# A change to a kernel

A Trainium2 kernel in raw Bass. Each change is traced through the code before it is run; then its result is given, and at the end why.

## The inputs

From the reference program:

~~~python
kernel_name = 'mk_adaln_ffn_d4_seqx_r8_b45e89'
~~~

The reference program's inputs, by name, type and shape:

~~~text
x: float32 [4, 256, 256]
fside_BxSxS_0: float32 [4, 256, 256]
cond_512: float32 [4, 64]
L0_cond_w: float32 [256]
L0_cond_u: float32 [256]
L0_ffn_gate_w: float32 [32, 256]
L0_ffn_gate_bias: float32 [32]
L0_ffn_fc1_w: float32 [128, 256]
L0_ffn_fc2_w: float32 [256, 128]
L0_ffn_w1: float32 [32, 128, 128]
L0_ffn_w2: float32 [32, 128, 128]
L0_ffn_shared_up_w: float32 [512, 256]
L0_ffn_shared_down_w: float32 [256, 512]
L1_cond_w: float32 [256]
L1_cond_u: float32 [256]
L1_ffn_W1: float32 [1024, 256]
L1_ffn_B1: float32 [1024]
L1_ffn_W2: float32 [256, 1024]
L1_ffn_B2: float32 [256]
L2_cond_w: float32 [256]
L2_cond_u: float32 [256]
L2_ffn_gate_weight: float32 [8, 256]
L2_ffn_gate_up_proj: float32 [8, 1024, 256]
L2_ffn_down_proj: float32 [8, 256, 512]
L3_cond_w: float32 [256]
L3_cond_u: float32 [256]
L3_ffn_w1: float32 [1024, 256]
L3_ffn_w2: float32 [1024, 256]
L3_ffn_w3: float32 [256, 1024]
~~~

## The kernel

This version passes the check below. Parts that the changes do not touch are left out, as marked.

~~~python
from contextlib import ExitStack
import concourse.bass as bass
from concourse import mybir
F32 = mybir.dt.float32
F32R = mybir.dt.float32r
BF16 = mybir.dt.bfloat16
F16 = mybir.dt.float16
I32 = mybir.dt.int32
ALU = mybir.AluOpType
ACT = mybir.ActivationFunctionType
AX = mybir.AxisListType
P = 128
B, S, C = 4, 256, 256
TOK = B * S
NT = TOK // P
KC = C // P
NBLK = B * KC
HALF = TOK // 2
TH = NT // 2
LAT = INTER = 128
E0, G0 = 32, 4
EG = E0 // G0
SH = 512
HID = 1024
E2, I2 = 8, 512
TOP2 = 2
# ... lines 27 to 32 stand in the diff
ROUND = 12582912.0
Q = 127.0
ROUTED_SCALE = 2.5
ROUTED = {"mk": 2, "lsub": 3, "slab": 4, "rows": 5, "dest": 6, "weights": 8}
TILES = {"": 0, "3": NT}
SUMMED = {"place": 1, "rows": 2, "dest": 3}
LOGITS = {"up": [1, 2, 4, 5], "back": [3, 6]}
TURNED = {"cond": [1, 2, 3, 6], "logit": [4, 5, 7, 8], "slab": 8}
def wait(eng, sem, value):
    if value > 0:
        eng.wait_ge(sem, value)
def build(nc, x_d, kt_d, te_d, w_d, u_d, sm_d, gbias_d, down_d, fc2_d, w1_d, w2_d,
          q1_d, q1b_d, q2_d, q2b_d, rt_d, gu_d, dn_d, t1_d, t2_d, t3_d, cond_d, y_d, cw_d, out_d):
    with ExitStack() as ctx:
        sems = {}
        def sem(name):
            if name not in sems:
                sems[name] = ctx.enter_context(nc.semaphore(name))
            return sems[name]
        cursor = [-(-nc.sbuf_base // 32) * 32]
        def sb(name, shape, dt=F32):
            size = 2 if dt in (BF16, F16) else 4
            for n in shape[1:]:
                size *= n
            t = nc.alloc_sbuf_tensor_at(name, shape, dt, offset=cursor[0])
            cursor[0] += -(-size // 32) * 32
            return t
        ident = sb("ident", [P, P])
        x = sb("x", [P, NT, C])
        kT = sb("kT", [P, NBLK, S])
        ekk = sb("ekk", [P, NBLK, 2, S])
        GT = sb("GT", [P, 2, NBLK, S])
        eu = sb("eu", [P, 2, 2, S])
        fw = sb("fw", [P, 2, 2, S])
        bw = sb("bw", [P, 2, 2, S])
# ... lines 68 to 86 left out
        te = sb("te", [P, B, 64])
        wl = sb("wl", [P, 4, KC])
        ul = sb("ul", [P, 4, KC])
        dec = sb("dec", [P, 4, B, KC])
        ubk = sb("ubk", [P, 4, B, KC])
        tfb = sb("tfb", [P, 4, B])
# ... lines 93 to 134 left out
        gu = sb("gu", [P, RING, KC, 2 * I2])
        dn = sb("dn", [P, RING, I2 // P, C])
        region2 = cursor[0]
        cursor[0] = region
        gy = sb("gy", [P, B, 2, 2, C])
# ... lines 140 to 144 left out
        sl = sb("sl", [P, 2, I2])
        hm = sb("hm", [P, 2, I2])
        hT2 = sb("hT2", [P, 2, I2 // P, P])
# ... lines 148 to 156 left out
        qT = sb("qT", [P, 2, KC, P], BF16)
        xp = sb("xp", [P, 2, HID])
        gl = sb("gl", [P, 3, HID])
        q2T = sb("q2T", [P, 2, HID // P, P], BF16)
        junk = sb("junk", [P, HID])
        cursor[0] = max(cursor[0], slot_end)
        xb = sb("xb", [P, RING, C])
        yb = sb("yb", [P, 2, C])
        rtraw = sb("rtraw", [P, KC, E2])
        lgs = sb("lgs", [P, NT, E2])
        r2 = sb("r2", [P, 10, NT, E2])
        slots = sb("slots", [P, 5, 2, NT])
        nblk = sb("nblk", [P, 6, E2])
        ahead = sb("ahead", [P, E2])
        owner_f = sb("owner_f", [P, 1])
        owner_i = sb("owner_i", [P, 1], I32)
        row_f = sb("row_f", [P, 4, NBW])
        row_i = sb("row_i", [P, NBW], I32)
        dest_i = sb("dest_i", [P, NBW], I32)
        cw2p = sb("cw2p", [P, 2, NT])
        ends.append(cursor[0])
        cursor[0] = max(ends)
        region3 = cursor[0]
        q1raw = sb("q1raw", [P, KC, HID])
        q2raw = sb("q2raw", [P, HID // P, C])
        q1w = sb("q1w", [P, KC, HID], BF16)
        q2w = sb("q2w", [P, HID // P, C], BF16)
        cursor[0] = region3
        traw = sb("traw", [P, KC * HID])
        tw = sb("tw", [P, 3, KC * HID], BF16)
        assert max(cursor[0], region3 + 24 * 1024) <= nc.sbuf_usable_end
        bank = [ctx.enter_context(nc.psum_tensor(f"bank{i}", [P, 512], F32)) for i in range(8)]
        def one(ap, spec, **kw):
            return ap.rearrange(spec, **kw)
        DONE = [NBLK, 3 * NBLK, 3 * NBLK, 4 * NBLK]
# ... lines 192 to 198 stand in the diff
            return bank[(4, 7)[d]][:, 0:S]
        def first_euk(n):
            return GT[:, 1, n, :]
        def cond_bank(n):
            return bank[(2, 3, 5, 6)[n % 4]]
        def cond2_bank(b):
            return bank[(4, 0, 1, 2)[b]]
        def xb_bank(b):
            return bank[5][:, 0:C]
        def total_bank(b):
            return bank[2 * (b % 2) + 1][:, 0:1]
        def y_bank(b):
            return bank[6][:, 0:C]
        def hidden_bank(half):
            return bank[(4, 7)[half]][:, 0:2 * P]
# ... lines 214 to 220 stand in the diff
        def cwT():
            return sm_raw[0:E0, :, :].rearrange("p k n -> p (k n)")[:, 0:TOK]
        def y_sorted(k, b):
            first_row = k * TOK + 2 * P * b
            return y_d[first_row:first_row + 2 * P, :].rearrange("(t p) c -> p t c", p=P)
        block = ctx.enter_context(nc.Block())
        @block.sync
        def _(sp):
            for b in range(B):
                sp.dma_start(kT[:, 2 * b:2 * b + 2, :], kt_d[:, 2 * b:2 * b + 2, :]).then_inc(sem(f"kT_in{b}"), 16)
                if b == 0:
                    for dst, src in ((te, te_d), (wl, w_d), (ul, u_d)):
                        sp.dma_start(dst[:], src).then_inc(sem("small_in"), 16)
            for b in range(2):
                sp.dma_start(x[:, TH * b:TH * b + TH, :], x_d[:, TH * b:TH * b + TH, :]).then_inc(sem(f"x_in{b}"), 16)
            sp.dma_start(sm_raw[:], sm_d).then_inc(sem("sm_in"), 16)
            sp.dma_start(gbias[:], gbias_d).then_inc(sem("l0_in"), 16)
            sp.dma_start(downw[:], down_d).then_inc(sem("l0_in"), 16)
            sp.dma_start(fc2w[:], fc2_d).then_inc(sem("l0_in"), 16)
            for dst, src in ((q1raw, q1_d), (q2raw, q2_d)):
                sp.dma_start(dst[:], src).then_inc(sem("q_in"), 16)
            for dst, src in ((b1bc, q1b_d), (b2bc, q2b_d)):
                sp.dma_start(dst[:], src).then_inc(sem("qb_in"), 16)
            def expert_w1(eg):
                wait(sp, sem("w1_split"), eg - 1)
                sp.dma_start(w1raw[:, eg % 2, :], w1_d[:, eg, :]).then_inc(sem(f"w1_in{eg % 2}"), 16)
            def expert_w2(eg):
                wait(sp, sem("y_done"), 8 * eg - 8)
                sp.dma_start(w2raw[:, eg % 2, :, :], w2_d[:, eg, :, :]).then_inc(sem(f"w2_in{eg % 2}"), 16)
            for eg in range(2):
                expert_w1(eg)
                expert_w2(eg)
            sp.wait_ge(sem("score_ready"), 3)
            sp.dma_start(cw_d, cwT()).then_inc(sem("rows_out"), 16)
            sp.wait_ge(sem("rows_out"), 16)
            sp.wait_ge(sem("sz_ready"), 8)
            for e in range(E0):
                if e % 4 == 0 and 2 <= e // 4 + 1 < EG:
                    expert_w1(e // 4 + 1)
                if e % 4 == 0 and e >= 8:
# ... lines 261 to 282 stand in the diff
                sp.dma_start(dn[:, b % RING, :, :], dn_d[bass.ds(e, 1), :, :, :].rearrange("o p k n -> p (o k) n")
# ... lines 284 to 295 stand in the diff
                up_weights(b)
                down_weights(b)
                if b in (8, 14):
                    ternary_in((1, 8, 14).index(b))
            sp.wait_ge(sem("y_out0"), 16 * ((NB + 1) // 2))
            sp.wait_ge(sem("y_out1"), 16 * (NB // 2))
            for b in range(B):
                sp.dma_start(gy[:, b, 0, :, :], y_sorted(0, b)).then_inc(sem(f"gy_in{b}"), 16)
            for t in range(NT):
                sp.wait_ge(sem("x4_ready"), t + 1)
                sp.dma_start(out_d[:, t, :], x[:, t, :]).then_inc(sem("out_done"), 16)
            sp.wait_ge(sem("out_done"), 16 * NT)
        @block.gpsimd
        def _(pool):
            def wait_alone(name, value):
                wait(pool, sem(name), value)
            pool.memset(ident[:], 0.0).then_inc(sem("consts"), 1)
            pool.memset(low4[:], 1.0).then_inc(sem("consts"), 1)
            pool.memset(low8[:], 1.0).then_inc(sem("consts"), 1)
            pool.memset(bw[:], 0.0).then_inc(sem("consts"), 1)
            pool.memset(below[:], 1.0).then_inc(sem("route_consts"), 1)
            pool.memset(every[:], 1.0).then_inc(sem("route_consts"), 1)
            pool.memset(ones8[:], 1.0).then_inc(sem("route_consts"), 1)
            pool.memset(ones[:], 1.0).then_inc(sem("route_consts"), 1)
            pool.memset(mk[:], 0.0).then_inc(sem("route_consts"), 1)
            pool.wait_ge(sem("consts"), 3)
            pool.affine_select(out=ident[:], in_=ident[:], compare_op=ALU.not_equal, fill=1.0, base=0,
                               pattern=[[-1, P]], channel_multiplier=1).then_inc(sem("ident_ready"), 1)
            for low, n in ((low4, G0), (low8, E2)):
                pool.affine_select(out=low[:], in_=low[:], compare_op=ALU.is_gt, fill=0.0, base=0,
                                   pattern=[[1, n], [-1, n]], channel_multiplier=0).then_inc(sem("consts"), 1)
            def route_consts():
                kw = dict(allow_small_or_imprecise_dtypes=True)
                pool.wait_ge(sem("route_consts"), 5)
# ... lines 330 to 371 left out
            for b in range(1, B):
# ... lines 373 to 388 left out
            for q in range(2 * EG):
# ... lines 390 to 399 left out
                if q in (13, 15):
                    o = (q - 13) // 2
                    pool.wait_ge(sem("q_round"), o + 1)
                    pool.tensor_scalar((q1w, q2w)[o][:], (q1raw, q2raw)[o][:], -ROUND, 1.0, ALU.add, ALU.mult
                                       ).then_inc(sem("q_quant"), 1)
# ... lines 405 to 419 left out
            def ternary_write(m):
                pool.wait_ge(sem("t_clipped"), m + 1)
                pool.tensor_scalar(tw[:, m, :], traw[:], -ROUND, 1.0, ALU.add, ALU.mult).then_inc(sem("t_quant"), 1)
            def gather_block(b):
                wait(pool, sem("xbt_ready"), b - RING + 1)
                pool.indirect_dma_start(xb[:, b % RING, :], None, cond_d,
                                        bass.IndirectOffsetOnAxis(ap=row_i[:, b:b + 1], axis=0)
                                        ).then_inc(sem(f"xb_in{b % RING}"), 16)
            def scatter_block(b):
                pool.wait_ge(sem("y_ready"), b + 1)
                pool.indirect_dma_start(y_d, bass.IndirectOffsetOnAxis(ap=dest_i[:, b:b + 1], axis=0), yb[:, b % 2, :], None
# ... lines 431 to 451 left out
            pool.wait_ge(sem("rows_out"), 16 * B + 16)
            for b in range(RING):
# ... lines 454 to 456 left out
            for b in range(NB):
                if b + RING < NB:
                    gather_block(b + RING)
# ... lines 460 to 513 left out
        def _(act):
# ... lines 515 to 521 left out
            def load_table(i, func):
                act.activation(table[:, i:i + 1], wl[:, 0, 0:1], func)
# ... lines 524 to 532 left out
            def sigmoid_x(l, halves=(0, 1)):
                for s in halves:
                    if l == 0:
                        act.wait_ge(sem(f"x_in{s}"), 16)
                    elif l == 1:
                        act.wait_ge(sem("x1_ready"), 2 * s + 2)
# ... lines 539 to 547 left out
            def sigmoid_pair(l, b):
                if l == 2:
                    act.wait_ge(sem("x2_ready"), 2 * b + 2)
# ... lines 551 to 571 left out
            for b in range(B):
# ... lines 573 to 589 left out
            load_table(0, ACT.Sigmoid)
# ... lines 591 to 608 left out
            load_table(4, ACT.Exp)
# ... lines 610 to 613 left out
                act.wait_ge(sem("gate_ready"), s + 2)
                act.activation(cwT()[:, HALF * s:HALF * s + HALF], bank[4 + s][0:E0, :], ACT.Copy).then_inc(sem("score_ready"), 1)
            wkv_exp(NBLK + 2, 0)
            for u in range(1, UNITS):
                if u + 1 < UNITS:
                    expert_relu(u + 1)
                expert_square(u)
                if u % 4 == 0 and u // 4 + 2 < 2 * EG:
                    wkv_exp(NBLK + u // 4 + 2, u // 4 % 2)
                if u == UNITS - 3:
                    latent_copy(0)
            load_table(5, ACT.Sigmoid)
            sigmoid_x(1, (0,))
            latent_copy(1)
            def l1_first(t):
                p = t % 2
                act.wait_ge(sem("q1t_ready"), t + 1)
                wait(act, sem("m1_ready"), t - 1)
                act.activation(qT[:, p, :, :], bank[4][:, 0:C], ACT.Copy, bias=-ROUND).then_inc(sem("q1T_ready"), 1)
            def l1_gelu(t):
                p = t % 2
                wait(act, sem("q2t_ready"), 2 * t - 4)
                act.wait_ge(sem("pre_ready"), t + 1)
                act.activation(gl[:, t % 3, :], xp[:, p, :], ACT.Gelu_apprx_tanh).then_inc(sem("gelu_ready"), 1)
            def l1_quant(t):
                p = t % 3
                act.wait_ge(sem("q2_scale"), t + 1)
                act.activation(gl[:, p, :], gl[:, p, :], ACT.Copy, bias=ROUND, scale=pt[:, 2, p:p + 1]
                               ).then_inc(sem("q2_ready"), 1)
            def l1_second(t, tag=""):
                p = t % 2
                wait(act, sem("m2_ready"), TILES[tag] + t - 1)
                for h in range(2):
                    act.wait_ge(sem("q2t_ready"), 2 * (TILES[tag] + t) + h + 1)
                    act.activation(q2T[:, p, 4 * h:4 * h + 4, :], bank[5 + h][:], ACT.Copy, bias=-ROUND
# ... lines 649 to 656 stand in the diff
            l1_first(3)
            for t in range(NT):
                if t < NT - 1:
                    l1_quant(t)
                if t + 2 < NT:
# ... lines 662 to 670 stand in the diff
            sigmoid_pair(2, 1)
            def cond_turned(b):
                act.wait_ge(sem("c2t_ready"), b + 1)
                act.activation(cT2[:, :, 2 * P * b:2 * P * b + 2 * P], cond2_bank(b)[:], ACT.Copy).then_inc(sem("cT2_ready"), 1)
            def logits_copy(b):
                act.wait_ge(sem("lT_ready"), LOGITS["up"][b])
                act.activation(lT[:, 2 * P * b:2 * P * b + 2 * P], bank[5 + b % 2][0:E2, 0:2 * P], ACT.Copy).then_inc(sem("cT2_ready"), 1)
            sigmoid_pair(2, 2)
            cond_turned(0)
            sigmoid_pair(2, 3)
            cond_turned(1)
            cond_turned(2)
            logits_copy(0)
            logits_copy(1)
            cond_turned(3)
            logits_copy(2)
            logits_copy(3)
            act.wait_ge(sem("kup3_ready"), NBLK)
            act.activation(euk3[:], euk3[:], ACT.Exp).then_inc(sem("euk3_ready"), 1)
            act.wait_ge(sem("routed"), ROUTED["lsub"])
            act.activation(r2[:, 1, :, :], r2[:, 1, :, :], ACT.Exp).then_inc(sem("lexp_ready"), 1)
            act.wait_ge(sem("owner_step"), 1)
            act.activation(ahead[:, 0:E2 - 1], starts[:, 1, 1:E2], ACT.Sign, scale=-1.0, bias=part_no[:, 0:1],
                           accum_out=owner_f[:, 0:1]).then_inc(sem("owner_step"), 1)
            act.wait_ge(sem("owner_step"), 2)
            act.activation(owner_i[:], owner_f[:], ACT.Copy, scale=0.5, bias=0.5 * (E2 - 1)).then_inc(sem("owner_step"), 1)
            act.wait_ge(sem("routed"), ROUTED["slab"])
            for t in range(NT):
                act.activation(slab_val[:].rearrange("p (k t) j -> p k t j", k=2)[:, :, t, :],
                               slab_of[:].rearrange("p (k t) j -> p k t j", k=2)[:, :, t, :], ACT.Copy, scale=token_no[:, t:t + 1]
                               ).then_inc(sem("cT2_ready"), 1)
            load_table(2, ACT.Silu)
            def block_turned(b):
                act.wait_ge(sem("xbt_ready"), b + 1)
                wait(act, sem("up_done"), b - 1)
# ... lines 706 to 730 left out
            load_table(0, ACT.Sigmoid)
            act.wait_ge(sem("y_out0"), 16 * ((NB + 1) // 2))
            act.wait_ge(sem("y_out1"), 16 * (NB // 2))
            for b in range(B):
                act.dma_start(gy[:, b, 1, :, :], y_sorted(1, b)).then_inc(sem(f"gy_in{b}"), 16)
            def pair_square(b):
                act.wait_ge(sem("cond_ready"), 12 + b + 1)
# ... lines 738 to 768 left out
            load_table(3, ACT.Silu)
            for t in range(-2, NT):
# ... lines 771 to 783 left out
                if t >= 0:
                    l1_second(t, "3")
        @block.vector
        def _(dve):
# ... lines 788 to 805 left out
            lbk, per_b = [P, 4, B, KC], tfb[:].rearrange("p i (o b q) -> p i o b q", o=1, q=1)
# ... lines 807 to 848 left out
            def make_cond(l, b):
# ... lines 850 to 855 left out
                dve.scalar_tensor_tensor(out=cond[:, 2 * b:2 * b + 2, :], in0=gain_bank(l, b)[:].rearrange("p (t c) -> p t c", t=2),
                                         scalar=tfb[:, 3, b:b + 1], in1=cond[:, 2 * b:2 * b + 2, :],
                                         op0=ALU.mult, op1=ALU.mult).then_inc(sem("cond_ready"), 1)
# ... lines 859 to 991 left out
            def add_routed(v):
                dve.wait_ge(sem("fo_ready"), v + 1)
                dve.tensor_tensor(x[:, 2 * v:2 * v + 2, :], latent_bank(v)[:].rearrange("p (t c) -> p t c", t=2),
                                  x[:, 2 * v:2 * v + 2, :], ALU.add).then_inc(sem("x1_ready"), 1)
# ... lines 996 to 1031 left out
            def row_scales(s):
                t = slice(TH * s, TH * s + TH)
                dve.wait_ge(sem("cond_ready"), 6 + 2 * s)
# ... lines 1035 to 1047 left out
            def l1_scales(t):
                p = t % 3
                wait(dve, sem("q2_ready"), t - 2)
                wait(dve, sem("x2_ready"), t - 2)
                dve.wait_ge(sem("gelu_ready"), t + 1)
                chain(dve.tensor_reduce(pt[:, 0, p:p + 1], gl[:, p, :], AX.X, ALU.max, apply_absolute_value=True))
                chain(dve.reciprocal(pt[:, 1, p:p + 1], pt[:, 0, p:p + 1]))
                dve.tensor_scalar(pt[:, 3, p:p + 1], pt[:, 0, p:p + 1], ws[:, 5:6], None, ALU.mult)
                dve.tensor_scalar(pt[:, 2, p:p + 1], pt[:, 1, p:p + 1], Q, None, ALU.mult).then_inc(sem("q2_scale"), 1)
            def l1_out(t):
                dve.wait_ge(sem("m2_ready"), t + 1)
                dve.wait_ge(sem("xb_ready"), t + 1)
                dve.scalar_tensor_tensor(out=x[:, t, :], in0=bank[7][:, 0:C], scalar=pt[:, 3, t % 3:t % 3 + 1],
                                         in1=x[:, t, :], op0=ALU.mult, op1=ALU.add).then_inc(sem("x2_ready"), 1)
            dve.wait_ge(sem("qb_in"), 32)
            make_cond(1, 0)
            make_cond(1, 1)
            row_scales(0)
            add_routed(2)
            add_routed(3)
            gain_reciprocal(3 * NBLK - 1, 1)
            gain_out(3 * NBLK - 1, 2, NBLK - 1, 1)
            l1_pre(0)
            make_cond(1, 2)
            make_cond(1, 3)
            l1_pre(1)
            row_scales(1)
            l1_scales(0)
            l1_pre(2)
            for t in range(NT):
                if t + 1 < NT:
                    l1_scales(t + 1)
                if t + 3 < NT:
                    l1_pre(t + 3)
                if t >= 1:
                    l1_out(t - 1)
                if t == NT - 2:
# ... lines 1085 to 1093 stand in the diff
            def per_token(i):
                return r2[:, i, :, 0:1].to_broadcast([P, NT, E2])
            dve.wait_ge(sem("route_consts"), 15)
            sq = [r2c[:, i, :, :].rearrange("p t (g h) -> p t g h", g=E2) for i in range(2)]
            for s in range(2):
                t = slice(TH * s, TH * s + TH)
                dve.wait_ge(sem("lT_ready"), LOGITS["back"][s])
                chain(dve.tensor_copy(lgs[:, t, :], lg[s]))
                ranks(lgs[:, t, :], low8, E2, sq[0][:, t, :, :], sq[1][:, t, :, :], r2[:, 5, t, :], TH)
                dve.tensor_scalar(mk[:, TH * s + 1:TH * s + TH + 1, :], r2[:, 5, t, :], float(TOP2), None, ALU.is_lt
                                  ).then_inc(sem("routed"), 1)
            chain(dve.tensor_reduce(r2[:, 0, :, 0:1], lgs[:], AX.X, ALU.max))
            dve.tensor_tensor(r2[:, 1, :, :], lgs[:], per_token(0), ALU.subtract).then_inc(sem("routed"), 1)
            place = bank[6][:, 0:NT * E2].rearrange("p (t e) -> p t e", e=E2)
            total = bank[6][:, NT * E2:(NT + 1) * E2]
            dve.wait_ge(sem("routed"), ROUTED["mk"])
            dve.wait_ge(sem("summed"), SUMMED["place"])
            steps = r2c[:, 0, 0, :].rearrange("p (e j) -> p e j", j=E2)
            chain(dve.tensor_tensor(steps, total.rearrange("p (e o) -> p e o", o=1).to_broadcast([P, E2, E2]),
                                    edge[:].rearrange("p (o j) -> p o j", o=1).to_broadcast([P, E2, E2]), ALU.is_gt))
            chain(dve.tensor_reduce(starts[:, 0, 1:E2 + 1], steps, AX.X, ALU.add))
            dve.tensor_tensor_scan(starts[:, 1, :], ones[:, 0:E2 + 1], starts[:, 0, :], 0.0, ALU.mult, ALU.add).then_inc(sem("owner_step"), 1)
            dve.wait_ge(sem("owner_step"), 1)
            first_of = starts[:, 1, 0:E2].rearrange("p (o e) -> p o e", o=1).to_broadcast([P, NT, E2])
            chain(dve.scalar_tensor_tensor(out=r2[:, 6, :, :], in0=place, scalar=1.0 / P, in1=first_of, op0=ALU.mult, op1=ALU.add))
            chain(dve.tensor_tensor(r2[:, 7, :, :], r2[:, 6, :, :], mk[:, 1:NT + 1, :], ALU.mult))
            dve.tensor_reduce(slots[:, 0, 1, :], r2[:, 7, :, :], AX.X, ALU.max)
            chain(dve.tensor_reduce(slots[:, 1, 0, :], r2[:, 7, :, :], AX.X, ALU.add))
            chain(dve.tensor_tensor(slots[:, 0, 0, :], slots[:, 1, 0, :], slots[:, 0, 1, :], ALU.subtract))
            chain(dve.tensor_scalar(slots[:, 3, :, :], slots[:, 0, :, :], -0.49609375, ROUND, ALU.add, ALU.add))
            chain(dve.scalar_tensor_tensor(out=slots[:, 4, :, :], in0=slots[:, 3, :, :], scalar=-ROUND, in1=slots[:, 0, :, :],
                                           op0=ALU.add, op1=ALU.subtract))
            slab_no = slots[:, 3, :, :].rearrange("p k t -> p (k t)")
            wide = [P, 2 * NT, NBW]
            dve.tensor_tensor(slab_of[:], slab_up[:].rearrange("p (o j) -> p o j", o=1).to_broadcast(wide),
# ... lines 1129 to 1160 left out
            def ternary_sum(m):
                dve.wait_ge(sem("t_in"), 16 * m + 16)
                dve.tensor_reduce(ws[:, 9 + m:10 + m], traw[:], AX.X, ALU.add, apply_absolute_value=True).then_inc(sem("tsum_part"), 1)
            def ternary_round(m):
# ... lines 1165 to 1169 left out
                chain(dve.tensor_scalar(traw[:], traw[:], ws[:, 18 + m:19 + m], ROUND, ALU.mult, ALU.add))
            def ternary_clip(m):
                dve.tensor_scalar(traw[:], traw[:], ROUND + 1.0, ROUND - 1.0, ALU.min, ALU.max).then_inc(sem("t_clipped"), 1)
# ... lines 1173 to 1204 left out
            def rms_max(b):
                t = slice(2 * b, 2 * b + 2)
                dve.wait_ge(sem("cond_ready"), 13 + b)
                dve.tensor_reduce(st[:, 6, t], cond[:, t, :], AX.X, ALU.max, apply_absolute_value=True
                                  ).then_inc(sem("c3_max"), 1)
            def rms_scales(s):
                t = slice(2 * s, 2 * s + 2)
# ... lines 1212 to 1219 left out
            for b in range(B):
# ... lines 1221 to 1263 left out
        def _(pe):
# ... lines 1265 to 1268 left out
            def turn_gain(l, b):
                units = {0: 2 * b + 2, 1: 2 * NBLK if b < 2 else 3 * NBLK - 1, 3: 3 * NBLK + 2 * b + 2}
                pe.wait_ge(sem("G_ready"), units.get(l, DONE[l]))
                if l == 0 and b == 2:
                    pe.wait_ge(sem("cond_ready"), 2)
                elif l == 0 and b == 3:
                    pe.wait_ge(sem("cond_ready"), 2)
                elif l == 1 and b == 2:
                    pe.wait_ge(sem("x1_ready"), 2)
                for u in range(2):
                    for k in range(KC):
                        ins = pe.transpose(gain_bank(l, b)[:, u * C + k * P:u * C + k * P + P],
                                           GT[:, l % 2, 2 * b + k, u * P:u * P + P], ident[:])
                ins.then_inc(sem("G_turned"), 1)
            def turn_cond(l, n0, s):
                pe.wait_ge(sem("cond_ready"), 4 * l + 2 * s + 2)
# ... lines 1285 to 1303 left out
            def shared_up(u):
                s, j = u // 4, u % 4
                wait(pe, sem("sh_ready"), u - 3)
                if u == 1:
                    pe.wait_ge(sem("cond_ready"), 3)
                for k in range(KC):
                    w = slice(E0 + LAT + j * P, E0 + LAT + j * P + P)
# ... lines 1311 to 1313 left out
            def latent(s):
                for k in range(KC):
                    w = slice(E0, E0 + LAT)
# ... lines 1317 to 1339 left out
            for n in range(6):
                first_den(n)
                first_num(n)
                if n == 2:
                    turn_gain(0, 0)
                if n == 4:
                    turn_gain(0, 1)
# ... lines 1347 to 1349 left out
            turn_gain(0, 2)
# ... lines 1351 to 1355 left out
            turn_gain(0, 3)
# ... lines 1357 to 1368 left out
            def expert_z(u):
                e, s = unit(u)
                slot, w = e // 4 % 2, slice(e % 4 * P, e % 4 * P + P)
# ... lines 1372 to 1389 left out
                        t = 2 * (v % 2) + half
                        ins = pe.matmul(latent_bank(v)[:, half * C:half * C + C],
                                        ylat[:, s, t * P:t * P + P], fc2w[:], start=True, stop=True)
                    ins.then_inc(sem("fo_ready"), 1)
            pe.wait_ge(sem("xl_low"), 2)
            for u in range(3):
                expert_z(u)
            shared_down(0)
            pe.wait_ge(sem("cw0_ready"), 1)
            pe.wait_ge(sem("score_ready"), 1)
            for t in range(NT):
                ins = pe.transpose(bank[4 + t // TH][0:E0, t % TH * P:t % TH * P + P], cw0[:, t, :], ident[:])
                if t % TH == TH - 1:
                    ins.then_inc(sem("gate_ready"), 1)
            expert_z(3)
            pe.wait_ge(sem("score_ready"), 3)
            shared_down(1)
            shared_down(2)
            pe.wait_ge(sem("sx_done"), 1)
            shared_down(3)
            pe.wait_ge(sem("sx_done"), 3)
            for u in range(UNITS):
                if u == 6:
                    pe.wait_ge(sem("wmax_part"), 2)
                    pe.wait_ge(sem("sx_done"), 4)
                    pe.transpose(bank[6][0:2, 0:P], ws[:, 0:2], ident[:]).then_inc(sem("wmax_ready"), 1)
                if u == 12:
                    pe.wait_ge(sem("wscale_ready"), 1)
                    pe.matmul(bank[6][:, 0:2], wmx[0:2, :], ident[0:2, 0:2], start=True, stop=True).then_inc(sem("wmax_ready"), 1)
                expert_y(u)
                if u + 4 < UNITS:
                    expert_z(u + 4)
                if u == UNITS - 4:
                    latent_out(0)
# ... lines 1424 to 1429 stand in the diff
                pe.wait_ge(sem(quant), t + 1)
                wait(pe, sem("q1T_ready"), TILES[tag] + t)
                for k in range(KC):
                    ins = pe.transpose(bank[4][:, k * P:k * P + P], qf[:, t % 2, k * P:k * P + P], ident[:])
                ins.then_inc(sem("q1t_ready"), 1)
            def first(t, tag, weights, banks):
                p = t % 2
                pe.wait_ge(sem("q1T_ready"), TILES[tag] + t + 1)
                if not tag:
                    wait(pe, sem("pre_ready"), t - 1)
                for n, (b, w) in enumerate(zip(banks(p), weights)):
                    if tag and n % 2 == 0:
                        wait(pe, sem("h3_ready"), 2 * t + n // 2 - 1)
                    if tag and t == 0:
                        pe.wait_ge(sem("cond_ready"), 13 + n)
                    for k in range(KC):
                        ins = pe.matmul(bank[b][:], qT[:, p, k, :], w(k), start=(k == 0), stop=(k == KC - 1))
                    if n % 2:
                        ins.then_inc(sem("m1" + tag + "_ready"), 1)
            def turn_hidden(t, tag, quant):
                pe.wait_ge(sem(quant), t + 1)
                for h in range(2):
                    wait(pe, sem("q2T_ready"), 2 * (TILES[tag] + t) - 1 + h)
                    for j in range(4):
                        c = 4 * h + j
                        ins = pe.transpose(bank[5 + h][:, j * P:j * P + P], gl[:, t % 3, c * P:c * P + P], ident[:])
                    ins.then_inc(sem("q2t_ready"), 1)
            def second(t, tag, out_ready, weight):
                wait(pe, sem(out_ready), t)
                for c in range(8):
                    if c % 4 == 0:
                        pe.wait_ge(sem("q2T_ready"), 2 * (TILES[tag] + t) + c // 4 + 1)
                    ins = pe.matmul(bank[7][:, 0:C], q2T[:, t % 2, c, :], weight(c), start=(c == 0), stop=(c == 7))
                ins.then_inc(sem("m2_ready"), 1)
            w_first = [lambda k, h=h: q1w[:, k, 512 * h:512 * h + 512] for h in range(2)]
            def l1_up(t):
                first(t, "", w_first, lambda p: (2 * p, 2 * p + 1))
            pe.wait_ge(sem("x1_ready"), 1)
# ... lines 1468 to 1497 stand in the diff
                    for j in range(2):
                        ins = pe.transpose(cond2_bank(b)[:, k * 2 * P + j * P:k * 2 * P + j * P + P],
                                           cond[:, 2 * b + j, k * P:k * P + P], ident[:])
                ins.then_inc(sem("c2t_ready"), 1)
            def logits_up(b):
                pe.wait_ge(sem("cT2_ready"), TURNED["cond"][b])
                if b >= 2:
                    pe.wait_ge(sem("cT2_ready"), TURNED["logit"][b - 2])
                for k in range(KC):
                    ins = pe.matmul(bank[5 + b % 2][0:E2, 0:2 * P], rtraw[:, k, :], cT2[:, k, 2 * P * b:2 * P * b + 2 * P],
                                    start=(k == 0), stop=(k == KC - 1))
                ins.then_inc(sem("lT_ready"), 1)
            def logits_back(b):
                pe.wait_ge(sem("cT2_ready"), TURNED["logit"][b])
                for t in (2 * b, 2 * b + 1):
                    ins = pe.transpose(bank[(7, 5)[t // TH]][:, t % TH * E2:t % TH * E2 + E2], lT[:, t * P:t * P + P], ident[0:E2, 0:E2])
                if b % 2:
                    ins.then_inc(sem("lT_ready"), 1)
            pe.wait_ge(sem("q1T_ready"), NT)
            turn_cond2(0)
            turn_cond2(1)
            pe.wait_ge(sem("q2T_ready"), 2 * NT)
            pe.wait_ge(sem("rt_in"), 16)
            logits_up(0)
            turn_cond2(2)
            logits_up(1)
            turn_cond2(3)
            logits_back(0)
            logits_back(1)
            logits_up(2)
            logits_up(3)
            logits_back(2)
            logits_back(3)
            pe.wait_ge(sem("route_consts"), 15)
            pe.wait_ge(sem("routed"), ROUTED["mk"])
            marks = mk[:].rearrange("p t e -> p (t e)")
            pe.matmul(bank[6][:, 0:(NT + 1) * E2], below[:], marks[:, E2:(NT + 2) * E2], start=True, stop=False)
            for j in range(NT, 0, -1):
                ins = pe.matmul(bank[6][:, (j - 1) * E2:(NT + 1) * E2], every[:], marks[:, 0:(NT + 2 - j) * E2],
                                start=False, stop=(j == 1), skip_group_check=(j > 1))
            ins.then_inc(sem("summed"), 1)
            for t in range(NT):
                for k in range(2):
                    pe.wait_ge(sem("lane_ready"), 2 * t + k + 1)
                    if k == 0:
                        pe.wait_ge(sem("cT2_ready"), TURNED["slab"] + t + 1)
                    if k == 0 and t == 0:
                        pe.wait_ge(sem("x2_ready"), NT)
                    ins = pe.matmul(bank[7][:, 0:NBW], lane_of[:, k * NT + t, :], slab_val[:, k * NT + t, :],
                                    start=(t == 0 and k == 0), stop=(t == NT - 1 and k == 1))
            ins.then_inc(sem("summed"), 1)
            pe.wait_ge(sem("routed"), ROUTED["slab"])
            for i in range(NT, 2 * NT):
                ins = pe.matmul(bank[6][:, 0:NBW], lane_of[:, i, :], slab_of[:, i, :], start=(i == NT), stop=(i == 2 * NT - 1))
            ins.then_inc(sem("summed"), 1)
            def ternary_total(m):
                pe.wait_ge(sem("tsum_part"), m + 1)
                pe.matmul(total_bank(4 + 6 * m), ones[:], ws[:, 9 + m:10 + m], start=True, stop=True).then_inc(sem("tsum_ready"), 1)
            def turn_block(b):
                pe.wait_ge(sem(f"xb_in{b % RING}"), 16 * (b // RING + 1))
                wait(pe, sem("xbT_ready"), b)
                for k in range(KC):
                    ins = pe.transpose(xb_bank(b)[:, k * P:k * P + P], xb[:, b % RING, k * P:k * P + P], ident[:])
# ... lines 1561 to 1571 stand in the diff
                        ins = pe.matmul(bank[2 * (b % 2) + up][:], xbT[:, b % 2, k, :], gu[:, b % RING, k, up * I2:up * I2 + I2],
                                        start=(k == 0), stop=(k == KC - 1))
                    ins.then_inc(sem("up_done" if up else "gate_done"), 1)
            def turn_block_hidden(b):
                pe.wait_ge(sem("hm_ready"), b + 1)
                for half in range(2):
                    wait(pe, sem("hT2_ready"), 2 * b + half - 1)
                    for j in range(2):
                        c = 2 * half + j
                        ins = pe.transpose(hidden_bank(half)[:, j * P:j * P + P], hm[:, b % 2, c * P:c * P + P], ident[:])
                    ins.then_inc(sem("ht_ready"), 1)
            def block_down(b):
                pe.wait_ge(sem(f"dn_in{b % RING}"), 16 * (b // RING + 1))
                wait(pe, sem("y_ready"), b)
                for j in range(4):
                    if j % 2 == 0:
                        pe.wait_ge(sem("hT2_ready"), 2 * b + j // 2 + 1)
                    ins = pe.matmul(y_bank(b), hT2[:, b % 2, j, :], dn[:, b % RING, j, :], start=(j == 0), stop=(j == 3))
                ins.then_inc(sem("d_done"), 1)
            def keep_going(out, n, lhs, rhs):
                for i in range(n):
                    pe.matmul(out, lhs, rhs, start=True, stop=True)
            keep_going(bank[3][:], 9, every[:], q1w[:, 0, 0:512])
            turn_block(0)
            for b in range(NB + 1):
                if b < NB:
                    gate_up(b)
                if b >= 1:
                    turn_block_hidden(b - 1)
                if b + 1 < NB:
                    turn_block(b + 1)
                if b >= 1:
                    block_down(b - 1)
            def x_rows(b):
                if b == 1:
# ... lines 1607 to 1617 left out
            for b in range(B):
                turn_gain(3, b)
            for b in range(B):
                x_rows(b)
            pe.wait_ge(sem("diag_ready"), 2 * NT)
            for b in range(B):
                y_rows(b)
            pe.wait_ge(sem("t_quant"), 3)
# ... lines 1626 to 1629 left out
            for t in range(-2, NT):
                if t + 2 < NT:
                    first(t + 2, "3", w_first, lambda p: (0, 2, 1, 3))
                if t == 0:
                    pe.wait_ge(sem("x3_ready"), B)
                if t >= 0:
                    turn_hidden(t, "3", "q23_ready")
# ... lines 1637 to 1640 left out
def kernel(x, fside_BxSxS_0, cond_512, L0_cond_w, L0_cond_u, L0_ffn_gate_w, L0_ffn_gate_bias, L0_ffn_fc1_w,
# ... lines 1642 to 1657 left out
    gu = np.asarray(L2_ffn_gate_up_proj).transpose(0, 2, 1).reshape(E2, KC, P, 2 * I2).transpose(0, 2, 1, 3)
    dn = np.asarray(L2_ffn_down_proj).transpose(0, 2, 1).reshape(E2, I2 // P, P, C).transpose(0, 2, 1, 3)
    ins = {
        "x": xs.reshape(NT, P, C).transpose(1, 0, 2),
        "kt": np.asarray(fside_BxSxS_0).reshape(B, S, KC, P).transpose(3, 0, 2, 1).reshape(P, NBLK, S),
        "te": spread(cond_512).reshape(P, B, 64),
# ... lines 1664 to 1674 left out
        "gu": gu, "dn": dn,
# ... lines 1676 to 1691 left out
~~~

## The check

Each version is built for the chip and then run in the instruction-level simulator with its race detector on. The run must end, and the outputs must be finite and agree with the reference within bounds. A version can fail by a data race, a semaphore race, a deadlock, NaN or inf, wrong values, a read of memory that it has not written, or a refusal by the build. The simulator fills memory that was never written with NaN and refuses most reads of bytes that still belong to an earlier tile.

## Change 1, to the kernel above

~~~diff
--- before.py
+++ after.py
@@ -27,6 +27,7 @@
 NB = (TOP2 * TOK + E2 * (P - 1)) // P
 NBW = 24
 RING = 3
+HALVED = 1
 CRING = 4
 UNITS = 2 * E0
 EARLY = NBLK
@@ -192,7 +193,7 @@
         def sT(n):
             return hT[0:n, :, :].rearrange("p a n -> p (a n)")
         def gain_bank(l, b):
-            return bank[((0, 1, 1, 7), (0, 1, 6, 5), (0, 1, 2, 3), (0, 2, 1, 3))[l][b]]
+            return bank[((0, 1, 1, 7), (0, 1, 6, 2), (0, 1, 2, 3), (0, 2, 1, 3))[l][b]]
         def x3_bank(b):
             return bank[(4, 5, 7, 6)[b]]
         def first_sum(d):
@@ -214,7 +215,7 @@
         def down_bank(v):
             return bank[(6, 4, 5, 6)[v]]
         def latent_bank(v):
-            return bank[(4, 6, 2, 7)[v]]
+            return bank[(4, 6, 5, 7)[v]]
         def unit(u):
             eg, r = u // 8, u % 8
             return (4 * eg + r % 4, r // 4) if eg == EG - 1 else (4 * eg + r // 2, r % 2)
@@ -261,22 +262,28 @@
                     expert_w2(e // 4)
                 wait(sp, sem("h0_ready"), 2 * (e - CRING) + 2)
                 sp.dma_start(cwb[:, e % CRING, :], cw_d[e:e + 1, :].to_broadcast([P, TOK])).then_inc(sem(f"cwb_in{e % CRING}"), 16)
+            def ternary_in(m):
+                if m == 0:
+                    sp.wait_ge(sem("q_quant"), 1)
+                wait(sp, sem("t_quant"), m)
+                sp.dma_start(traw[:], (t1_d, t2_d, t3_d)[m]).then_inc(sem("t_in"), 16)
+            ternary_in(0)
             sp.wait_ge(sem("x1_ready"), 4)
             sp.dma_start(rtraw[:], rt_d).then_inc(sem("rt_in"), 16)
             for b in range(B):
                 sp.wait_ge(sem("cond_ready"), 8 + b + 1)
                 sp.dma_start(cond_d.rearrange("(t p) c -> p t c", p=P)[:, 2 * b:2 * b + 2, :],
                              cond[:, 2 * b:2 * b + 2, :]).then_inc(sem("rows_out"), 16)
-            def ternary_in(m):
-                if m == 0:
-                    sp.wait_ge(sem("x2_ready"), NT)
-                wait(sp, sem("t_quant"), m)
-                sp.dma_start(traw[:], (t1_d, t2_d, t3_d)[m]).then_inc(sem("t_in"), 16)
             def up_weights(b):
                 e = sp.value_load(owner_i[b:b + 1, 0:1], min_val=0, max_val=E2 - 1)
                 wait(sp, sem("up_done"), b - RING + 1)
                 sp.dma_start(gu[:, b % RING, :, :], gu_d[bass.ds(e, 1), :, :, :].rearrange("o p k n -> p (o k) n")
                              ).then_inc(sem(f"gu_in{b % RING}"), 16)
+            def half_weights(b, up):
+                e = sp.value_load(owner_i[b:b + 1, 0:1], min_val=0, max_val=E2 - 1)
+                n = slice(up * I2, up * I2 + I2)
+                sp.dma_start(gu[:, b % RING, :, n], gu_d[bass.ds(e, 1), :, :, n].rearrange("o p k n -> p (o k) n")
+                             ).then_inc(sem(f"gu_in{b % RING}" if up else "half_in"), 16)
             def down_weights(b):
                 e = sp.value_load(owner_i[b:b + 1, 0:1], min_val=0, max_val=E2 - 1)
                 wait(sp, sem("d_done"), b - RING + 1)
@@ -284,12 +291,12 @@
                              ).then_inc(sem(f"dn_in{b % RING}"), 16)
             sp.wait_ge(sem("owner_step"), 3)
             up_weights(0)
+            half_weights(HALVED, 0)
             sp.wait_ge(sem("xb_in0"), 16)
-            up_weights(1)
+            half_weights(HALVED, 1)
             down_weights(0)
             sp.wait_ge(sem("xb_in1"), 16)
             down_weights(1)
-            ternary_in(0)
             for b in range(2, NB):
                 if b == 2:
                     sp.wait_ge(sem("xb_in2"), 16)
@@ -649,8 +656,8 @@
                                    ).then_inc(sem("q2T_ready"), 1)
             l1_first(0)
             sigmoid_x(1, (1,))
+            load_table(1, ACT.Gelu_apprx_tanh)
             l1_first(1)
-            load_table(1, ACT.Gelu_apprx_tanh)
             l1_gelu(0)
             l1_first(2)
             l1_gelu(1)
@@ -662,9 +669,9 @@
                     l1_gelu(t + 2)
                 if t == NT - 2:
                     l1_quant(t + 1)
-                l1_second(t)
                 if t == NT - 1:
                     load_table(6, ACT.Sigmoid)
+                l1_second(t)
                 if t + 4 < NT:
                     l1_first(t + 4)
             sigmoid_pair(2, 0)
@@ -1085,9 +1092,9 @@
                     for i in range(NBLK):
                         dve.tensor_scalar(euk3[:, i, :], kT[:, i, :], col(ubf, 3 * NBLK + i), 30.0, ALU.add, ALU.min
                                           ).then_inc(sem("kup3_ready"), 1)
-            l1_out(NT - 1)
             make_cond(2, 0)
             make_cond(2, 1)
+            l1_out(NT - 1)
             make_cond(2, 2)
             make_cond(2, 3)
             lg = [bank[i][:, 0:TH * E2].rearrange("p (t e) -> p t e", e=E2) for i in (7, 5)]
@@ -1424,6 +1431,7 @@
                 if u >= UNITS - 3 and u < UNITS - 1:
                     turn_gain(1, u - UNITS + 3)
             turn_gain(1, 2)
+            turn_gain(1, 3)
             latent_out(1)
             pe.wait_ge(sem("q_quant"), 2)
             def turn_rows(t, tag, quant):
@@ -1468,30 +1476,24 @@
             turn_rows(0, "", "q1_ready")
             l1_up(0)
             turn_rows(1, "", "q1_ready")
-            turn_gain(1, 3)
-            pe.wait_ge(sem("x1_ready"), 3)
+            pe.wait_ge(sem("cond_ready"), 8)
             l1_up(1)
             turn_rows(2, "", "q1_ready")
             l1_up(2)
             turn_rows(3, "", "q1_ready")
             l1_up(3)
             pe.wait_ge(sem("x1_ready"), 4)
-            pe.wait_ge(sem("cond_ready"), 8)
             for t in range(NT):
-                if t < NT - 1:
-                    turn_hidden(t, "", "q2_ready")
+                turn_hidden(t, "", "q2_ready")
                 if t + 4 < NT:
                     turn_rows(t + 4, "", "q1_ready")
                 if t == NT - 2:
                     pe.wait_ge(sem("pre_ready"), NT)
-                    turn_gain(2, 0)
-                    turn_gain(2, 1)
-                    turn_hidden(NT - 1, "", "q2_ready")
+                    for b in range(B):
+                        turn_gain(2, b)
                 second(t, "", "x2_ready", lambda c: q2w[:, c, :])
                 if t + 4 < NT:
                     l1_up(t + 4)
-            turn_gain(2, 2)
-            turn_gain(2, 3)
             def turn_cond2(b):
                 pe.wait_ge(sem("cond_ready"), 8 + b + 1)
                 for k in range(KC):
@@ -1561,11 +1563,14 @@
                 ins.then_inc(sem("xbt_ready"), 1)
             def gate_up(b):
                 pe.wait_ge(sem("xbT_ready"), b + 1)
-                pe.wait_ge(sem(f"gu_in{b % RING}"), 16 * (b // RING + 1))
+                if b != HALVED:
+                    pe.wait_ge(sem(f"gu_in{b % RING}"), 16 * (b // RING + 1))
                 wait(pe, sem("hm_ready"), b - 1)
                 if b in (4, 10, 16):
                     ternary_total((4, 10, 16).index(b))
                 for up in range(2):
+                    if b == HALVED:
+                        pe.wait_ge(sem(f"gu_in{b % RING}" if up else "half_in"), 16)
                     if up and b in (4, 10, 16):
                         pe.wait_ge(sem("tsum_read"), (4, 10, 16).index(b) + 1)
                     for k in range(KC):
~~~

### Trace

1. The hunks in order:
- `HALVED = 1`: a constant.
- `gain_bank(1,3)` goes from bank 5 to bank 2.
- `latent_bank(2)` goes from bank 2 to bank 5.
- SP: `ternary_in(0)` moves to just after the `cwb` loop, waiting `q_quant >= 1` in place of `x2_ready >= NT`. Block 1's `gu` load becomes two halves, on `half_in` and `gu_in1`.
- ACT: `load_table(1, Gelu)` goes before `l1_first(1)`, and `load_table(6, Sigmoid)` before the last `l1_second`.
- DVE: `l1_out(NT-1)` moves after `make_cond(2,1)`.
- PE: `turn_gain(1,3)` goes before `latent_out(1)`. `cond_ready >= 8` goes before `l1_up(1)`, replacing the wait `x1_ready >= 3`. The tail now turns all four layer-2 gains at t=6, and `turn_hidden(7)` comes at t=7.
- PE `gate_up`: separate waits for block 1.

2. Bank 2 at the new `turn_gain(1,3)`. Is its old reader finished? The four-ahead loop (`expert_z(u + 4)` after `expert_y(u)`) and the passing turns into banks 0 and 1 at u=61 and 62 suggest z in banks 0 to 3, though the bank names are left out. By the end of the loop `expert_y(63)` has been issued. Its input is derived from unit 63's z through ACT, so the earlier ACT reads of z are complete. The old code put `latent_out(1)` into bank 2 at nearly this point. The G wait is `3 * NBLK - 1` for both b=2 and b=3, so `turn_gain(1,2)` has already satisfied it. No wait here depends on `latent_out(1)`.

3. Who overwrites bank 2 next? `l1_up(1)` uses banks 2 and 3. Before it stands `pe.wait_ge(sem("cond_ready"), 8)`: four from layer 0, four from layer 1, so `make_cond(1,3)` has read bank 2. Can that wait cycle? On DVE the order is `make_cond(1,0)`, `(1,1)`, `row_scales(0)`, `add_routed(2)`, `add_routed(3)`, gain work, `l1_pre(0)`, `make_cond(1,2)`, `(1,3)`. `add_routed` needs `fo_ready` 3 and 4 from `latent_out(1)`, issued earlier. `l1_pre(0)` needs `l1_up(0)`, also earlier. ACT runs `l1_first(0)` and then `sigmoid_x(1,(1,))`, which needs `x1_ready` 4. Nothing needs `l1_up(1)`, so there is no cycle.

4. Bank 5 for `latent_bank(2)`. Bank 5 earlier held shared-down v=2, the gate transposes, and possibly an expert accumulator. The `sx_done >= 3` and `score_ready >= 3` waits precede the unit loop and cover the first two. If it holds an accumulator, `latent_out(1)` reads `ylat` for s=1, written by `latent_copy(1)`, which reads that accumulator; `latent_copy(0)` precedes it on ACT. The wait inside `latent_out` is left out. If `latent_copy(1)` signalled in parts, v=2 could overlap a remaining part; no printed line shows that. The next writer is `turn_hidden(0)`, after `x1_ready >= 4`, which includes `add_routed(2)`. Bank 6 (`gain_bank(1,2)`) is covered by the moved `cond_ready >= 8`, and bank 7 by `x1_ready` 4.

5. `traw` against `q1raw`. Both start at `region3`: `q1raw` is 2·1024·4 = 8192 bytes and `traw` is 8192 bytes, so `traw` overlays `q1raw` exactly. It does not touch `q2raw` (8192–16384), `q1w` (16384–20480) or `q2w`. Pool's `q_quant` number 1 is o=0 (q=13), on the instruction that reads `q1raw` and writes `q1w`; it followed `q_round`. So SP's DMA comes after the last printed read. The `tw` writes fall on `q2raw` and `q1w` only after `t_clipped`, downstream of DVE's routing code, so the early load does not bring them forward. `tw[:, 2]` overlays `q1w` at m=2, whose total is issued in `gate_up(16)`, after `keep_going`.

6. Can SP stall there? Pool reaches q=13 using weights whose loads SP has issued by e=24 (`expert_w1(7)`), and `q1raw` came at the start. The wait follows the whole `cwb` loop, so those loads do not depend on later SP code. `ternary_in(1)` and `(2)` wait `t_quant` 1 and 2, and `t_in` rises 16 at a time as before.

7. Half weights. For b=1 the slices are columns 0:512 and 512:1024 of `gu[:, 1]`, two runs per partition, disjoint. The source `[1, P, KC, 512]` rearranges to `[P, KC, 512]`, matching the destination. PE at b=1, up=0 waits `half_in >= 16`; only that one DMA increments it. At up=1 it waits `gu_in1 >= 16`. The Trainium skill's DMA page says that only the full 16 means all data landed, and that two DMAs in flight on one semaphore can fill the count before the first has landed; here they use two. The next increment of `gu_in1` is block 4, where `up_weights(4)` waits `up_done >= 2`, after PE consumed both halves. Block 4 waits 32 = 16·(4//3+1), which agrees.

8. Does `gu` slot 1 cover bytes still in use when the first half is issued before `xb_in0`? The allocation before `gu` is left out, and `gy` overlays it but is loaded after all blocks. `up_weights(0)` is already issued at `owner_step >= 3` into the neighbouring slot. Routing scratch is allocated after `max(cursor[0], slot_end)`, apart from the parts left out. No printed conflict.

9. Layer-1 tail on PE. At t=6: `turn_hidden(6)` needs `q2_ready` 7. Then `pre_ready >= 8` frees banks 0 to 3, and the four gains go to 0, 1, 2, 3. G_ready 24 comes from `gain_out(3 * NBLK - 1, ...)`, ahead of `l1_pre(0)`. `second(6)` needs `x2_ready` 6 (`l1_out(5)` in DVE's t=6 trip) and `q2T_ready` 14 from `l1_second(6)`. ACT runs `l1_quant(7)` before that, needing `q2_scale` 8; `l1_scales(7)` needs `x2_ready` 5, `q2_ready` 5 and `gelu_ready` 8, all earlier. At t=7 `turn_hidden(7)` waits `q2T_ready` 13 and 14, already posted; `l1_second(7)` follows, then `second(7)` with `x2_ready` 7 from `l1_out(6)`. This drains.

10. `l1_out(7)` after two `make_cond` calls. `sigmoid_pair(2,0)` and `(2,1)` need `x2_ready` 2 and 4 only, and follow `l1_second(7)` on ACT; `second(7)` needs neither. `sigmoid_pair(2,3)` needs 8, from `l1_out(7)`, which DVE issues after `make_cond(2,1)`. No cycle. Its `pt` slot 7%3=1 has no later writer in this loop. Is bank 7 overwritten too soon? `logits_back(0)` waits `cT2_ready` 4, and ACT passes `sigmoid_pair(2,3)` (x2_ready 8) before `cond_turned(1)`. That closes it.

11. `turn_cond2` uses banks 4, 0, 1, 2. It waits `cond_ready` 9 to 12, so each bank's gain has been consumed: bank 0 at 10, bank 1 at 11, bank 2 at 12. `make_cond(2,0)` and `(2,1)` overwrite `cond` tiles 0 to 3, whose layer-1 rows were used long before `l1_out(6)`.

12. ACT tables. `l1_first(1)` and `l1_second(7)` use only Copy, and the Trainium skill's ScalarE page puts copy in every set. `l1_gelu(7)` precedes the Sigmoid load.

13. Nothing printed breaks. The riskiest new access is `latent_out(1)` into bank 5, closed by its dependence on `latent_copy(1)` and by `x1_ready >= 4` before `turn_hidden`. Next is `traw` over `q1raw`, closed by `q_quant >= 1`. Left-out lines keep some doubt. The forecast is a pass.

Verdict before the run: it passes the check (chance of passing: 84 in 100).

### Result

The version passed the check. It also gave the right result on a Trainium2 chip.

## Why change 1 passed

A near version failed with a semaphore race:

~~~text
SemaphoreRace: PE (I-5375) waits for semaphore $134 half_in >= 16, which can be met by SP (I-302) (incremented it to 16) and also by SP (I-319) (incremented it to 32): on hardware the wait may pass after either.
~~~

From that version to this one:

~~~diff
--- before.py
+++ after.py
@@ -284,5 +284,5 @@
                 n = slice(up * I2, up * I2 + I2)
                 sp.dma_start(gu[:, b % RING, :, n], gu_d[bass.ds(e, 1), :, :, n].rearrange("o p k n -> p (o k) n")
-                             ).then_inc(sem("half_in"), 16)
+                             ).then_inc(sem(f"gu_in{b % RING}" if up else "half_in"), 16)
             def down_weights(b):
                 e = sp.value_load(owner_i[b:b + 1, 0:1], min_val=0, max_val=E2 - 1)
@@ -1565,5 +1565,5 @@
                 pe.wait_ge(sem("xbT_ready"), b + 1)
                 if b != HALVED:
-                    pe.wait_ge(sem(f"gu_in{b % RING}"), 16 * (b // RING + (b % RING != HALVED)))
+                    pe.wait_ge(sem(f"gu_in{b % RING}"), 16 * (b // RING + 1))
                 wait(pe, sem("hm_ready"), b - 1)
                 if b in (4, 10, 16):
@@ -1571,5 +1571,5 @@
                 for up in range(2):
                     if b == HALVED:
-                        pe.wait_ge(sem("half_in"), 16 * (up + 1))
+                        pe.wait_ge(sem(f"gu_in{b % RING}" if up else "half_in"), 16)
                     if up and b in (4, 10, 16):
                         pe.wait_ge(sem("tsum_read"), (4, 10, 16).index(b) + 1)
~~~

The change could most easily have broken at block 1's weight load, now two DMAs in flight with PE waiting between them. It holds because each half has its own semaphore: `.then_inc(sem(f"gu_in{b % RING}" if up else "half_in"), 16)` on SP, and on PE `pe.wait_ge(sem(f"gu_in{b % RING}" if up else "half_in"), 16)`. Only the first half raises `half_in`; the second raises `gu_in1`, whose next increment, block 4's, is issued behind `up_done`.

The near version put both halves on `half_in` and waited `16 * (up + 1)`. Its message says PE (I-5375) waiting for `half_in >= 16` can be met by SP (I-302), which takes it to 16, and also by SP (I-319), which takes it to 32. That wait is the up=0 one. No printed line makes SP's second half wait for PE's first wait or for the first half's completion; only `xb_in0` stands between the two issues.

The deciding rule is behind the message: an increment that a wait did not count must be ordered after the wait or after the increments that the wait counted. The Trainium skill's DMA page gives the chip's reason: two DMAs in flight on one semaphore can fill the count before the first has landed, so each in-flight buffer needs its own. Moving the second half to `gu_in1` also makes block 4's expected count `16 * (b // RING + 1)` = 32 again.

The trace in hindsight. The forecast was right. Step 7 decided it: it names `half_in` and `gu_in1`, cites the shared-semaphore rule, and recounts block 4's wait as 32, which agrees. Steps 2, 4 and 8 leaned on left-out lines: the z banks, the wait inside `latent_out`, and the allocation before `gu`. The pass shows that the simulator met no race there. Step 13 ranked `latent_out(1)` into bank 5 as riskiest, while the near version's failure lay in the half-weight semaphores.

To carry over. When one DMA is split into halves that a consumer awaits separately, check whether both can be in flight on one semaphore; if nothing orders the second issue behind the first wait or behind the first half's completion, each half needs its own.
